# A change to a kernel

A Trainium2 kernel in raw Bass. Each change is traced through the code before it is run; then its result is given, and at the end why.

## The inputs

From the reference program:

~~~python
kernel_name = 'mk_gps_d1_gnn_r8_305a37'
~~~

The reference program's inputs, by name, type and shape:

~~~text
x: float32 [12500, 256]
src: int32 [200000]
dst: int32 [200000]
L0_gnn_weight: float32 [256, 256]
L0_gnn_attn_l: float32 [4, 64]
L0_gnn_attn_r: float32 [4, 64]
L0_mix_Wq: float32 [256, 256]
L0_mix_Wk: float32 [256, 256]
L0_mix_Wv: float32 [256, 256]
L0_mix_Wm: float32 [256, 256]
L0_mix_W1: float32 [512, 512]
L0_mix_W2: float32 [512, 256]
L0_mix_g1: float32 [256]
L0_mix_b1: float32 [256]
L0_mix_g2: float32 [256]
L0_mix_b2: float32 [256]
L0_ffn_sW1: float32 [256, 256]
L0_ffn_sb1: float32 [256]
L0_ffn_sW2: float32 [256, 128]
L0_ffn_sb2: float32 [128]
L0_ffn_sW3: float32 [128, 256]
L0_ffn_sb3: float32 [256]
L0_ffn_eW1: float32 [4, 256, 128]
L0_ffn_eb1: float32 [4, 128]
L0_ffn_eW2: float32 [4, 128, 64]
L0_ffn_eb2: float32 [4, 64]
L0_ffn_eW3: float32 [4, 64, 256]
L0_ffn_eb3: float32 [4, 256]
L0_ffn_gW: float32 [256, 4]
L0_ffn_gb: float32 [4]
~~~

## The kernel

This version passes the check below. Parts that the changes do not touch are left out, as marked.

~~~python
from contextlib import ExitStack
import concourse.bass as bass
from concourse import mybir
F32 = mybir.dt.float32
F32R = mybir.dt.float32r
I32 = mybir.dt.int32
ALU = mybir.AluOpType
ACT = mybir.ActivationFunctionType
AXX = mybir.AxisListType.X
N_NODES = 12500
C = 256
HEADS, HEAD_CH = 4, 64
MIX_HEADS, MIX_CH = 8, 32
EXPERTS, TOPK = 4, 2
LN_EPS, ATT_EPS = 1e-5, 1e-6
P = 128
R = 125
T = 4
GR = R * T
NG = N_NODES // GR
CK = C // P
BANK = 512
XT_W = C + HEADS
XA_W = XT_W + HEADS
KX_W = C + 2
W_AT, W_TOTAL = {}, 0
# ... lines 27 to 30 left out
def gps_layer(nc, A):
    ctx = ExitStack()
    with ctx:
        def sb(name, shape, dt=F32, stack=ctx):
            return stack.enter_context(nc.sbuf_tensor(name, shape, dt))
        sems = {}
        def sem(name):
            if name not in sems:
                sems[name] = ctx.enter_context(nc.semaphore("s_" + name))
            return sems[name]
        def need(eng, name, count):
            if not (isinstance(count, int) and count <= 0):
                eng.wait_ge(sem(name), count)
        table_xt = nc.dram_tensor("table_xt", [N_NODES, XT_W], F32)
        table_al = nc.dram_tensor("table_al", [N_NODES, HEADS], F32)
# ... lines 46 to 63 left out
        b2_bc = sb("b2_bc", [R, C])
# ... lines 65 to 68 left out
        e2_bias = sb("e2_bias", [P, 2])
        gate_bias = sb("gate_bias", [P, 1])
        beats = sb("beats", [R, EXPERTS, 2, EXPERTS])
        neg_half = sb("neg_half", [R, T])
        eps = sb("eps", [R, T])
        gate_rows = sb("gate_rows", [R, T, P])
        rs1 = sb("rs1", [R, T])
        xb = [sb(f"xb{n}", [R, T, C]) for n in range(2)]
        bn = sb("bn", [R, T, 6])
        mv = [sb(f"mv_{n}", [R, T, 2]) for n in "xmyz"]
        rs = [sb(f"rs_{n}", [R, T]) for n in "xmyz"]
        nm = [sb(f"nm_{n}", [R, T]) for n in "xmyz"]
        veps = [sb(f"veps_{n}", [R, T]) for n in "xmyz"]
        nmean = [sb(f"nmean_{n}", [R, T]) for n in "xmyz"]
        LX, LM, LY, LZ = range(4)
        ctx1 = ExitStack()
        w_raw = sb("w_raw", [P, W_TOTAL], stack=ctx1)
        wk_raw = sb("wk_raw", [P, CK, C], stack=ctx1)
        wk_hi = sb("wk_hi", [P, CK, C], F32R, stack=ctx1)
        wk_lo = sb("wk_lo", [P, CK, C], F32R, stack=ctx1)
        wx_raw = sb("wx_raw", [P, CK, XA_W], stack=ctx1)
# ... lines 90 to 102 left out
        xn1 = [sb(f"xn1_{n}", [R, T, C], stack=ctx1) for n in range(2)]
# ... lines 104 to 115 left out
        row_n = sb("row_n", [R, T, C])
        row_z = sb("row_z", [R, T, C])
        base = sb("base", [R, T, C])
        xmid = [sb(f"xmid{n}", [R, T, C]) for n in range(2)]
# ... lines 120 to 134 left out
        e1_lo = sb("e1_lo", [P, 4, GR], F32R)
        s2_hi = sb("s2_hi", [P, GR], F32R)
        s2_lo = sb("s2_lo", [P, GR], F32R)
        relu = [sb(f"relu{n}", [P, 2, GR]) for n in range(3)]
        logits = sb("logits", [P, GR])
        idx = [sb(f"idx{n}", [R, 2, T], I32) for n in range(2)]
        xg = sb("xg", [R, T, XT_W])
        ag = sb("ag", [R, T, HEADS])
        soft = sb("soft", [R, 2, T, 4])
        soft_s = sb("soft_s", [R, 2, T])
        cmpb = sb("cmpb", [R, T, EXPERTS, 2, EXPERTS])
        rank = sb("rank", [R, T, EXPERTS])
        top_e = sb("top_e", [R, T, EXPERTS])
        top_s = sb("top_s", [R, T])
        top_hi = sb("top_hi", [R, T, EXPERTS], F32R)
        gateT = sb("gateT", [P, GR], F32R)
        gnn = sb("gnn", [R, T, HEAD_CH])
        psum = ctx.enter_context(nc.psum_tensor("psum", [P, 8, BANK], F32))
        def colT(b, n=None):
            return psum[:, b, 0:GR] if n is None else psum[:, b:b + n, 0:GR]
        def rowt(b, j, w=C):
            return psum[0:R, b + j // 2, (j % 2) * C:(j % 2) * C + w]
        def rows4(b):
            return psum[0:R, b:b + 2, :].rearrange("p b (j n) -> p (b j) n", j=2)
        def wslice(t, name, chunk, lo=0, n=None):
            at, cols = W_AT[name]
            at += chunk * cols + lo
            return t[:, at:at + (cols if n is None else n)]
        def split_mm(pe, out, w, x, first, last):
            (wh, wl), (xh, xl) = w, x
            pe.matmul(out, wh, xh, start=first, stop=False)
            pe.matmul(out, wh, xl, start=False, stop=False)
            return pe.matmul(out, wl, xh, start=False, stop=last)
        block = ctx.enter_context(nc.Block())
        def steps(eng, step, first, last):
            turns = (last - first) // 2
            with eng.Fori(first, first + 2 * turns, 2) as i:
                step(i, first % 2)
                step(i + 1, (first + 1) % 2)
            for i in range(first + 2 * turns, last):
                step(i, i % 2)
        def dma16(v, par):
            return 16 * (v // 2 + 1) if isinstance(v, int) else 8 * (v - par) + 16
        def load_idx(sp, v, par):
            sp.dma_start(idx[par][:, 0, :], src_rows[v]).then_inc(sem(f"idx{par}"), 16)
            sp.dma_start(idx[par][:, 1, :], dst_rows[v]).then_inc(sem(f"idx{par}"), 16)
        def wr(name, chunks):
            at, cols = W_AT[name]
            return w_raw[:, at:at + chunks * cols].rearrange("p (c n) -> p c n", c=chunks)
        def rows_of(name):
            return A[name].rearrange("(c p) n -> p c n", p=P)
        def column(name):
            return A[name].rearrange("(c p) -> p c", p=P)
# ... lines 188 to 217 left out
        def enter_phase2(eng):
            for name in ("p1_pe", "p1_act", "p1_dve", "p1_pool", "tables"):
                need(eng, name, 1)
        @block.sync
        def _(sp):
            def load_x(v, par, prefix):
                sp.dma_start(xb[par][:], x_rows[v]).then_inc(sem(f"{prefix}{par}"), 16)
            load_x(0, 0, "x")
            for to, of in first_loads:
                sp.dma_start(to, of).then_inc(sem("w_first"), 16)
            load_x(1, 1, "x")
            need(sp, "zeroed", 1)
            for to, of in later_loads:
                sp.dma_start(to, of, allow_slow_non_contiguous=True).then_inc(sem("w_later"), 16)
            def phase1(v, par, more=True):
                if more:
                    need(sp, "xn1", v + 1)
                    load_x(v + 2, par, "x")
                need(sp, "xts", 2 * (v + 1))
                sp.dma_start(xt_rows[v], xts[par][:, :, 0:XT_W]).then_inc(sem(f"tab{par}"), 16)
                sp.dma_start(al_rows[v], xts[par][:, :, XT_W:XA_W]).then_inc(sem(f"tab{par}"), 16)
            steps(sp, phase1, 0, NG - 3)
            for v in range(NG - 3, NG):
                phase1(v, v % 2, more=v + 2 < NG)
            need(sp, "xn1", NG)
            load_x(0, 0, "y")
            load_x(1, 1, "y")
            need(sp, "tab0", 32 * ((NG + 1) // 2))
            need(sp, "tab1", 32 * (NG // 2))
            sp.nop().then_inc(sem("tables"), 1)
            enter_phase2(sp)
            load_idx(sp, 0, 0)
            load_idx(sp, 1, 1)
            def phase2(i, par, a=True, c=True, more=True):
                if a and more:
                    need(sp, "gath", 128 * (i + 1))
                    load_idx(sp, i + 2, par)
                if c:
                    need(sp, "out", i - 1)
                    sp.dma_start(out_rows[i - 2], xmid[par][:]).then_inc(sem(f"st{par}"), 16)
                if a and more:
                    need(sp, "t", i + 1)
                    load_x(i + 2, par, "y")
            phase2(0, 0, c=False)
            phase2(1, 1, c=False)
            steps(sp, phase2, 2, NG - 2)
            for i in range(NG - 2, NG + 2):
                phase2(i, i % 2, a=i < NG, more=False)
            need(sp, "st0", 16 * ((NG + 1) // 2))
            need(sp, "st1", 16 * (NG // 2))
        @block.tensor
        def _(pe):
            def transposes(src, b, done):
                for c in range(CK):
                    for j in range(T):
                        last = pe.transpose(psum[:, b + c, j * R:(j + 1) * R], src[:, j, c * P:(c + 1) * P],
                                            ident[0:R, 0:R])
                last.then_inc(sem(done), 1)
            def tile(t, c, j):
                return t[:, c, j * R:(j + 1) * R]
            def p1_transpose(v, par):
                need(pe, "xn1", v + 1)
                need(pe, "x1T", v)
                transposes(xn1[par], 0, "x1t")
            def p1_k(v, par):
                need(pe, "x1T", v + 1)
                need(pe, "kf", v)
                for j in range(T):
                    for c in range(CK):
                        last = split_mm(pe, rowt(2, j), (tile(x1T_hi[par], c, j), tile(x1T_lo[par], c, j)),
                                        (wk_hi[:, c, :], wk_lo[:, c, :]), c == 0, c == CK - 1)
                last.then_inc(sem("k_mm"), 1)
            def p1_table(v, par, pair):
                need(pe, "xts", 2 * v + pair)
                for j in (2 * pair, 2 * pair + 1):
                    for c in range(CK):
                        last = split_mm(pe, psum[0:R, 4 + j % 2, 0:XA_W],
                                        (tile(x1T_hi[par], c, j), tile(x1T_lo[par], c, j)),
                                        (wx_hi[:, c, :], wx_lo[:, c, :]), c == 0, c == CK - 1)
                last.then_inc(sem("xt_mm"), 1)
            def p1_kx(v, par, pair, first=False, last=False):
                if pair == 0:
                    need(pe, "k_split", v + 1)
                    need(pe, "x_split", v + 1)
                for j in (2 * pair, 2 * pair + 1):
                    for q in range(CK):
                        end = split_mm(pe, psum[:, 6 + q, 0:KX_W],
                                       (k_hi[par][:, j, q * P:(q + 1) * P], k_lo[par][:, j, q * P:(q + 1) * P]),
                                       (xr_hi[par][:, j, :], xr_lo[par][:, j, :]),
                                       first and j == 0, last and j == T - 1)
                if pair == 1:
                    end.then_inc(sem("kx"), 1)
            def phase1(v, par, kx=True, more=True):
                p1_k(v, par)
                if more:
                    p1_transpose(v + 1, 1 - par)
                for pair in range(2):
                    p1_table(v, par, pair)
                    if kx:
                        p1_kx(v - 1, 1 - par, pair, first=isinstance(v, int) and v == 1)
# ... lines 318 to 347 left out
            def w1_part(half, o, b, x):
                for c in range(CK):
                    k = 2 * half + c
                    last = split_mm(pe, colT(b), (wslice(w_hi, "W1", k, o * P, P), wslice(w_lo, "W1", k, o * P, P)),
                                    (x[0][:, c, :], x[1][:, c, :]), k == 0, k == 3)
                return last
            def hidden(name, chunk, o, b, x, n=CK):
                for c in range(n):
                    last = split_mm(pe, colT(b), (wslice(w_hi, name, chunk + c, o * P, P),
                                                  wslice(w_lo, name, chunk + c, o * P, P)),
                                    (x[0][:, c, :], x[1][:, c, :]), c == 0, c == n - 1)
                return last
            def w2_pair(i, pair, c):
                if pair == 0:
                    need(pe, "h_lo", 2 * i)
                if c:
                    need(pe, *(("s1_relu", 2 * (i - 1)), ("e1_relu", 4 * (i - 2) + 1))[pair])
                for j in (2 * pair, 2 * pair + 1):
                    for k in range(4):
                        last = split_mm(pe, rowt(0, j), (tile(h_hi, k, j), tile(h_lo, k, j)),
                                        (wslice(w_hi, "W2", k), wslice(w_lo, "W2", k)), k == 0, k == 3)
                last.then_inc(sem("w2"), 1)
            def phase2(i, par, a=True, b=True, c=True):
                xT, mT, zT = (xT_hi, xT_lo), (mT_hi, mT_lo), (z_hi, z_lo)
                if b:
# ... lines 373 to 501 left out
        def _(act):
            def normalize(out, src, which, done):
                for j in range(T):
                    last = act.activation(out[:, j, :], src(j), ACT.Identity,
                                          bias=nm[which][:, j:j + 1], scale=rs[which][:, j:j + 1])
                last.then_inc(sem(done), 1)
            def p1_norm(v, par):
                need(act, "rs_x1", v + 1)
                need(act, "x1t", v - 1)
                need(act, "x_split", v - 1)
                normalize(xn1[par], lambda j: xb[par][:, j, :], LX, "xn1")
            def p1_copyT(v, par):
                need(act, "x1t", v + 1)
                need(act, "xt_mm", 2 * (v - 1))
                act.activation(x1T_hi[par][:], colT(0, 2), ACT.Copy).then_inc(sem("x1T_hi"), 1)
            def phase1(v, par, more=2):
                need(act, "k_mm", v + 1)
                need(act, "k_split", v)
                act.activation(kf[:], rows4(2), ACT.Exp).then_inc(sem("k_exp"), 1)
                if more >= 1:
                    p1_copyT(v + 1, 1 - par)
                for pair in range(2):
                    need(act, "xt_mm", 2 * v + pair + 1)
                    if pair == 0:
                        need(act, f"tab{par}", 2 * dma16(v - 2, par))
                    act.activation(xts[par][:, 2 * pair:2 * pair + 2, :], psum[0:R, 4:6, 0:XA_W],
                                   ACT.Copy).then_inc(sem("xts"), 1)
                if more >= 2:
                    p1_norm(v + 2, par)
# ... lines 531 to 554 left out
            act.nop().then_inc(sem("p1_act"), 1)
            def relu_split(out, hi, b, bias, count, mm, done):
                need(act, mm, count)
                act.activation(out, colT(b), ACT.Relu, bias=bias)
                act.activation(hi, colT(b), ACT.Relu, bias=bias).then_inc(sem(done), 1)
            def soft_part(a, c):
                return soft[:, 0 if c else 1:2 if a else 1, :, :]
            def phase2(i, par, a=True, b=True, c=True):
# ... lines 563 to 565 left out
                if c:
                    need(act, "rs_z", i - 1)
                    need(act, "zt", i - 2)
                    normalize(row_z, lambda j: xmid[par][:, j, :], LZ, "z_norm")
                if a:
                    need(act, "rs_x", i + 1)
                    if b:
                        need(act, "mt", i)
                    normalize(row_n, lambda j: xb[par][:, j, :], LX, "x_norm")
                if b:
                    need(act, "e2_lo", i - 2)
                for o in range(2):
                    if b:
                        relu_split(relu[0][:, o, :], h_hi[:, o, :], 4 + o, h_bias[:, o:o + 1],
                                   4 * (i - 1) + o + 1, "h_mm", "h_relu")
                    if c and o == 0:
                        need(act, "zt", i - 1)
                        act.activation(z_hi[:], colT(0, 2), ACT.Copy).then_inc(sem("z_hi"), 1)
# ... lines 584 to 605 left out
                if c:
                    for e in range(EXPERTS):
# ... lines 608 to 613 left out
                        if e == 1:
                            need(act, "gates", i - 1)
                            act.activation(top_e[:], soft[:, 0, :, :], ACT.Exp).then_inc(sem("top_exp"), 1)
                if a:
                    need(act, "dt", i + 1)
# ... lines 619 to 639 left out
            enter_phase2(act)
            phase2(0, 0, b=False, c=False)
            phase2(1, 1, c=False)
            phase2(2, 0)
            steps(act, phase2, 3, NG)
            phase2(NG, NG % 2, a=False)
            phase2(NG + 1, (NG + 1) % 2, a=False, b=False)
        @block.vector
        def _(dve):
            tt, ts, stt = dve.tensor_tensor, dve.tensor_scalar, dve.scalar_tensor_tensor
            def stats(tiles, src):
                for j in tiles:
                    dve.bn_stats(bn[:, j, :], src(j))
            def aggregate(which, done):
                dve.drain()
                for j in range(T):
                    last = dve.bn_aggr(mv[which][:, j, :], bn[:, j, :])
                last.then_inc(sem(done), 1)
            def p1_stats(v, par):
                dve.drain()
                need(dve, f"x{par}", dma16(v, par))
                need(dve, "rs_x1", v)
                stats(range(T), lambda j: xb[par][:, j, :])
                aggregate(LX, "mv_x1")
            p1_stats(0, 0)
            need(dve, "w_first", 16 * len(first_loads))
            dve.tensor_copy(wk_hi[:], wk_raw[:])
            for s in range(2):
                tt(attn_prod[:, s, :, :], wx_raw[:, :, 0:C],
                   attn_bc[:, s, :].unsqueeze(1).broadcast_to([P, CK, C]), ALU.mult)
            dve.drain()
            tt(wk_lo[:], wk_raw[:], wk_hi[:], ALU.subtract)
            for s in range(2):
                dve.reduce_sum(wx_raw[:, :, C + HEADS * s:C + HEADS * (s + 1)],
                               attn_prod[:, s, :, :].rearrange("p c (h d) -> p c h d", h=HEADS), AXX)
            dve.drain()
            dve.tensor_copy(wx_hi[:], wx_raw[:])
            dve.drain()
            tt(wx_lo[:], wx_raw[:], wx_hi[:], ALU.subtract).then_inc(sem("w_split1"), 1)
            p1_stats(1, 1)
            def p1_lowT(v, par):
                need(dve, "x1T_hi", v + 1)
                tt(x1T_lo[par][:], colT(0, 2), x1T_hi[par][:], ALU.subtract).then_inc(sem("x1T"), 1)
            def phase1(v, par, more=2):
                if more >= 2:
                    p1_stats(v + 2, par)
                need(dve, "kx", v - 1)
                need(dve, "xn1", v + 1)
                if isinstance(v, int) and v < 2:
                    need(dve, "xr_ones", 1)
                dve.tensor_copy(xr_hi[par][:, :, 0:C], xn1[par][:]).then_inc(sem("xr_hi"), 1)
                need(dve, "k_exp", v + 1)
                ts(kf[:], kf[:], 1.0, None, ALU.min)
                if more >= 1:
                    p1_lowT(v + 1, 1 - par)
                dve.drain()
                stt(kf[:], rows4(2), 1.0, kf[:], ALU.add, ALU.max).then_inc(sem("kf"), 1)
                dve.drain()
                dve.tensor_copy(k_hi[par][:], kf[:]).then_inc(sem("k_hi"), 1)
# ... lines 699 to 703 left out
            def small_constants():
# ... lines 705 to 725 left out
                dve.drain()
                ts(w2_nmean[:], w2_nmean[:], -1.0 / C, None, ALU.mult).then_inc(sem("w2_mean"), 1)
                tt(gate_w[:, :, EXPERTS:2 * EXPERTS], gw_raw[:], gate_w[:, :, 0:EXPERTS], ALU.subtract)
                tt(out_bias[64:64 + EXPERTS + 1, :], ob_raw[64:64 + EXPERTS + 1, :], ob_hi[64:64 + EXPERTS + 1, :],
                   ALU.subtract)
            def second_parts(n):
                need(dve, "w_hi", n + 1)
                lo, hi = plain_parts[n]
                tt(w_lo[:, lo:hi], w_raw[:, lo:hi], w_hi[:, lo:hi], ALU.subtract)
                if n == 1:
                    for k in range(4):
                        stt(wslice(w_lo, "W2", k), wslice(w_raw, "W2", k), w2_nmean[:, k:k + 1],
                            wslice(w_hi, "W2", k), ALU.add, ALU.subtract)
                if n == 2:
                    for c in range(CK):
                        stt(wslice(w_lo, "W1", 2 + c), wslice(w_raw, "W1", 2 + c), g1_col[:, c:c + 1],
                            wslice(w_hi, "W1", 2 + c), ALU.mult, ALU.subtract)
# ... lines 743 to 757 left out
            for q in range(CK):
                last = tt(kvT[:, q, :], psum[:, 4, q * P:(q + 1) * P], head_mask[:], ALU.mult)
            last.then_inc(sem("kvT"), 1)
            second_parts(2)
            need(dve, "g_hi", 1)
            tt(g_lo[:], psum[:, 5, :].rearrange("p (q n) -> p q n", q=CK), g_hi[:],
               ALU.subtract).then_inc(sem("g_split"), 1)
            dve.nop().then_inc(sem("p1_dve"), 1)
            def soft_chain_in(i, a, c):
                lt = psum[0:R, 4, :].rearrange("p (j n) -> p j n", j=T)
                if c:
                    need(dve, "ltt", i - 1)
                    dve.tensor_copy(soft[:, 0, :, :], lt[:, :, EXPERTS:2 * EXPERTS])
                if a:
                    need(dve, "gath", 128 * (i + 1))
                    tt(soft[:, 1, :, :], ag[:], xg[:, :, C:C + HEADS], ALU.add)
                dve.drain()
                if c:
                    tt(soft[:, 0, :, :], lt[:, :, 0:EXPERTS], soft[:, 0, :, :], ALU.add).then_inc(sem("l_read"), 1)
                if a:
                    stt(soft[:, 1, :, :], soft[:, 1, :, :], 0.01, soft[:, 1, :, :], ALU.mult, ALU.max)
                s, m = soft_views(a, c)
                dve.drain()
                dve.reduce_max(m, s, AXX)
                dve.drain()
                tt(s, s, m.unsqueeze(3).broadcast_to(s.shape), ALU.subtract).then_inc(sem("soft_sub"), 1)
            def soft_views(a, c):
                lo, hi = (0 if c else 1), (2 if a else 1)
                return soft[:, lo:hi, :, :], soft_s[:, lo:hi, :]
            def soft_chain_out(i, a, c):
                s, m = soft_views(a, c)
                need(dve, "soft_exp", i + 1)
                dve.reduce_sum(m, s, AXX)
                dve.drain()
                dve.reciprocal(m, m)
                dve.drain()
                last = tt(s, s, m.unsqueeze(3).broadcast_to(s.shape), ALU.mult)
                if c:
                    last.then_inc(sem("gates"), 1)
                dve.drain()
            def compare(i):
                g = soft[:, 0, :, :]
                for n, op in enumerate((ALU.is_ge, ALU.is_gt)):
                    tt(cmpb[:, :, :, n, :], g.unsqueeze(2).broadcast_to([R, T, EXPERTS, EXPERTS]),
                       g.unsqueeze(3).broadcast_to([R, T, EXPERTS, EXPERTS]), op)
                dve.drain()
                cm = cmpb[:].rearrange("p t e n j -> p t (e n j)")
                tt(cm, cm, beats[:].rearrange("p e n j -> p (e n j)").unsqueeze(1).broadcast_to(
                    [R, T, 2 * EXPERTS * EXPERTS]), ALU.mult)
                dve.drain()
                dve.reduce_sum(rank[:], cmpb[:].rearrange("p t e n j -> p t e (n j)"), AXX)
            def top_weights(i):
                dve.drain()
                need(dve, "top_exp", i - 1)
                need(dve, "gt", i - 2)
                stt(top_e[:], rank[:], float(TOPK), top_e[:], ALU.is_lt, ALU.mult)
                dve.drain()
                dve.reduce_sum(top_s[:], top_e[:], AXX)
                dve.drain()
                dve.reciprocal(top_s[:], top_s[:])
                dve.drain()
                tt(top_e[:], top_e[:], top_s[:].unsqueeze(2).broadcast_to([R, T, EXPERTS]), ALU.mult)
                dve.drain()
                dve.tensor_copy(top_hi[:], top_e[:])
                dve.drain()
                for at in (0, 64):
                    dve.tensor_copy(gate_rows[:, :, at:at + EXPERTS], top_hi[:])
                tt(gate_rows[:, :, 32:32 + EXPERTS], top_e[:], top_hi[:], ALU.subtract).then_inc(sem("gate_rows"), 1)
            def one_over_den(i):
                need(dve, "den", i + 1)
                ts(rden[:], psum[0:R, 6, 0:T * MIX_HEADS].rearrange("p (j h) -> p j h", j=T), ATT_EPS, None, ALU.add)
                dve.drain()
                dve.reciprocal(rden[:], rden[:])
                dve.drain()
                dve.tensor_copy(rden_hi[:], rden[:])
                dve.drain()
                dve.tensor_copy(den_rows[:, :, 0:MIX_HEADS], rden_hi[:])
                tt(den_rows[:, :, 32:32 + MIX_HEADS], rden[:], rden_hi[:], ALU.subtract).then_inc(sem("den_rows"), 1)
            def graph_layer(i):
                need(dve, "base", i)
                for h in range(HEADS):
                    for j in range(T):
                        part = xg[:, j, h * HEAD_CH:(h + 1) * HEAD_CH]
                        al = soft[:, 1, j, h:h + 1]
                        if h == 0:
                            last = ts(gnn[:, j, :], part, al, nm[LX][:, j:j + 1], ALU.mult, ALU.add)
                        else:
                            last = stt(gnn[:, j, :], part, al, gnn[:, j, :], ALU.mult, ALU.add)
                    if h == HEADS - 1:
                        last.then_inc(sem("gnn"), 1)
                    dve.drain()
            def phase2(i, par, a=True, b=True, c=True):
                if b:
                    need(dve, "mT_hi", i)
                    tt(mT_lo[:], colT(0, 2), mT_hi[:], ALU.subtract).then_inc(sem("mT"), 1)
                if a:
                    dve.drain()
                    need(dve, f"y{par}", dma16(i, par))
                    need(dve, "rs_x", i)
                    stats(range(T), lambda j: xb[par][:, j, :])
                    aggregate(LX, "mv_x")
                if c:
                    need(dve, "z_hi", i - 1)
                    tt(z_lo[:], colT(0, 2), z_hi[:], ALU.subtract).then_inc(sem("zT"), 1)
                if a:
                    need(dve, "xT_hi", i + 1)
                    tt(xT_lo[:], colT(2, 2), xT_hi[:], ALU.subtract).then_inc(sem("xT"), 1)
                if a or c:
                    soft_chain_in(i, a, c)
                    soft_chain_out(i, a, c)
                if c:
                    compare(i)
                if a:
                    need(dve, "q_exp", i + 1)
                    ts(qf[:], qf[:], 1.0, None, ALU.min)
                    dve.drain()
                    stt(qf[:], colT(6, 2), 1.0, qf[:], ALU.add, ALU.max).then_inc(sem("q"), 1)
                if c:
                    top_weights(i)
                if a:
                    one_over_den(i)
                    graph_layer(i)
                if b:
                    need(dve, "w2", 2 * i - 1)
                    need(dve, "rs_y", i - 1)
                    stats((0, 1), lambda j: rowt(0, j))
                if a:
                    need(dve, "dx", i + 1)
                    tt(qf[:], qf[:], colT(6, 2), ALU.mult).then_inc(sem("q_den"), 1)
                if b:
                    need(dve, "w2", 2 * i)
                    stats((2, 3), lambda j: rowt(0, j))
                    aggregate(LY, "mv_y")
                if a:
                    need(dve, "qz_hi", i + 1)
                    tt(z_lo[:], qf[:], z_hi[:], ALU.subtract).then_inc(sem("qz"), 1)
                if b:
                    need(dve, "rs_y", i)
                    need(dve, f"st{1 - par}", dma16(i - 3, 1 - par))
                    for j in range(T):
                        last = stt(xmid[1 - par][:, j, :], rowt(0, j), rs[LY][:, j:j + 1], g2_bc[:],
                                   ALU.mult, ALU.mult)
                    last.then_inc(sem("y"), 1)
                if c:
                    need(dve, "e2_relu", 2 * (i - 1))
                    need(dve, "gb", i - 1)
                    tt(relu[0][:], relu[0][:], colT(4, 2), ALU.mult).then_inc(sem("e2g"), 1)
                if a:
                    dve.drain()
                    need(dve, "rs_m", i)
                    for pair in range(2):
                        need(dve, "m_mm", 2 * i + pair + 1)
                        stats((2 * pair, 2 * pair + 1), lambda j: rowt(6, j))
                    aggregate(LM, "mv_m")
                if c:
                    need(dve, "e2_hi", i - 1)
                    tt(h_lo[:, 0:2, :], relu[0][:], h_hi[:, 0:2, :], ALU.subtract).then_inc(sem("e2_lo"), 1)
                if b:
                    dve.drain()
                    need(dve, "base", i)
                    tt(xmid[1 - par][:], xmid[1 - par][:], base[:], ALU.add).then_inc(sem("xmid"), 1)
                    dve.drain()
                    need(dve, "rs_z", i - 1)
                    stats(range(T), lambda j: xmid[1 - par][:, j, :])
                    aggregate(LZ, "mv_z")
                if a:
                    dve.drain()
                    for j in range(T):
                        last = stt(base[:, j, :], xb[par][:, j, :], rs1[:, j:j + 1], b2_bc[:], ALU.mult, ALU.add)
                    last.then_inc(sem("t"), 1)
                if c:
                    need(dve, "out_mm", i - 1)
                    tt(xmid[par][:], xmid[par][:], rows4(2), ALU.add).then_inc(sem("out"), 1)
            enter_phase2(dve)
            need(dve, "masks", 1)
            phase2(0, 0, b=False, c=False)
            phase2(1, 1, c=False)
            phase2(2, 0)
            steps(dve, phase2, 3, NG)
            phase2(NG, NG % 2, a=False)
            phase2(NG + 1, (NG + 1) % 2, a=False, b=False)
        @block.gpsimd
        def _(pool):
            ptt, pts = pool.tensor_tensor, pool.tensor_scalar
            def rstd(which, mvs, count, done, plus_one=False):
                need(pool, mvs, count)
                ptt(veps[which][:], mv[which][:, :, 1], eps[:], ALU.add)
                pts(nmean[which][:], mv[which][:, :, 0], -1.0, None, ALU.mult)
                pool.drain()
                ptt(rs[which][:], veps[which][:], neg_half[:], ALU.pow)
                pool.drain()
                if plus_one:
                    pts(rs1[:], rs[which][:], 1.0, None, ALU.add)
                ptt(nm[which][:], nmean[which][:], rs[which][:], ALU.mult).then_inc(sem(done), 1)
            pool.memset(ident[:], 0.0)
            pool.memset(neg_half[:], -0.5)
            pool.memset(eps[:], LN_EPS)
            pool.drain()
            pool.affine_select(out=ident[:], in_=ident[:], compare_op=ALU.not_equal, fill=1.0, base=0,
                               pattern=[[-1, P]], channel_multiplier=1).then_inc(sem("ident"), 1)
            rstd(LX, "mv_x1", 1, "rs_x1")
            pool.memset(ew2_raw, 0.0)
            pool.memset(gate_bias[:], 0.0)
            pool.memset(gate_w[:].bitcast(F32), 0.0)
            pool.memset(out_bias[:].bitcast(F32), 0.0).then_inc(sem("zeroed"), 1)
            for n in range(2):
                pool.memset(xr_hi[n][:, :, C:C + 1].bitcast(F32), 1.0)
                pool.memset(xr_hi[n][:, :, C + 1:C + 2].bitcast(F32), 0.0)
                last = pool.memset(xr_lo[n][:, :, C:C + 2].bitcast(F32), 0.0)
            last.then_inc(sem("xr_ones"), 1)
            def p1_rstd(v):
                need(pool, "xn1", v)
                rstd(LX, "mv_x1", v + 1, "rs_x1")
            def phase1(v, par, more=True):
                if more:
                    p1_rstd(v + 2)
                need(pool, "xr_hi", v + 1)
                need(pool, "kx", v - 1)
                ptt(xr_lo[par][:, :, 0:C], xn1[par][:], xr_hi[par][:, :, 0:C], ALU.subtract).then_inc(sem("x_split"), 1)
                need(pool, "k_hi", v + 1)
                ptt(k_lo[par][:], kf[:], k_hi[par][:], ALU.subtract).then_inc(sem("k_split"), 1)
            p1_rstd(1)
            phase1(0, 0)
            pool.memset(beats[:], 1.0)
            pool.memset(gate_rows[:], 0.0)
            pool.memset(den_rows[:], 0.0)
            pool.drain()
            for at in (0, 64):
                pool.memset(gate_rows[:, :, at + EXPERTS:at + EXPERTS + 1], 1.0)
            for n, sign in ((0, 1), (1, -1)):
                last = pool.affine_select(out=beats[:, :, n, :], in_=beats[:, :, n, :], compare_op=ALU.is_gt, fill=0.0,
                                          base=0, pattern=[[sign, EXPERTS], [-sign, EXPERTS]], channel_multiplier=0)
            last.then_inc(sem("masks"), 1)
            phase1(1, 1)
            steps(pool, phase1, 2, NG - 3)
            for v in range(NG - 3, NG):
                phase1(v, v % 2, more=v + 2 < NG)
            pool.nop().then_inc(sem("p1_pool"), 1)
            def low(out, src, hi, done):
                ptt(out, src, hi, ALU.subtract).then_inc(sem(done), 1)
            def phase2(i, par, a=True, b=True, c=True):
                if a:
                    need(pool, f"idx{par}", 2 * dma16(i, par))
                    need(pool, "t", i)
                    need(pool, "gnn", i)
                    rstd(LX, "mv_x", i + 1, "rs_x", plus_one=True)
                    for j in range(T):
                        pool.indirect_dma_start(xg[:, j, :], None, table_xt.ap(), bass.IndirectOffsetOnAxis(
                            idx[par][:, 1, j:j + 1], 0)).then_inc(sem("gath"), 16)
                        pool.indirect_dma_start(ag[:, j, :], None, table_al.ap(), bass.IndirectOffsetOnAxis(
                            idx[par][:, 0, j:j + 1], 0)).then_inc(sem("gath"), 16)
                if b:
                    for n in range(2):
                        need(pool, "h_relu", 4 * (i - 1) + 2 * n + 2)
                        low(h_lo[:, 2 * n:2 * n + 2, :], relu[n][:], h_hi[:, 2 * n:2 * n + 2, :], "h_lo")
                if c:
                    need(pool, "s1_relu", 2 * (i - 1))
                    low(s1_lo[:], relu[2][:], s1_hi[:], "s1_lo")
                if b:
                    need(pool, "t", i)
                    need(pool, "gnn", i)
                    bv = base[:].rearrange("p j (h d) -> p j h d", h=HEADS)
                    ptt(bv, bv, gnn[:].unsqueeze(2).broadcast_to([R, T, HEADS, HEAD_CH]),
                        ALU.add).then_inc(sem("base"), 1)
                if c:
                    for n in range(2):
                        need(pool, "e1_relu", 4 * (i - 2) + 2 * n + 2)
                        low(e1_lo[:, 2 * n:2 * n + 2, :], relu[n][:], e1_hi[:, 2 * n:2 * n + 2, :], "e1_lo")
                if b:
                    need(pool, "y", i - 1)
                    rstd(LY, "mv_y", i, "rs_y")
                if c:
                    need(pool, "s2_relu", i - 1)
                    low(s2_lo[:], relu[2][:, 0, :], s2_hi[:], "s2_lo")
                if a:
                    need(pool, "m_norm", i)
                    rstd(LM, "mv_m", i + 1, "rs_m")
                if b:
                    need(pool, "z_norm", i - 1)
                    rstd(LZ, "mv_z", i, "rs_z")
            enter_phase2(pool)
            phase2(0, 0, b=False, c=False)
            phase2(1, 1, c=False)
            phase2(2, 0)
            steps(pool, phase2, 3, NG)
            phase2(NG, NG % 2, a=False)
            phase2(NG + 1, (NG + 1) % 2, a=False, b=False)
_INS = ["x", "src", "dst", "L0_gnn_weight", "L0_gnn_attn_l", "L0_gnn_attn_r", "L0_mix_Wq", "L0_mix_Wk", "L0_mix_Wv",
        "L0_mix_Wm", "L0_mix_W1", "L0_mix_W2", "L0_mix_g1", "L0_mix_b1", "L0_mix_g2", "L0_mix_b2", "L0_ffn_sW1",
        "L0_ffn_sb1", "L0_ffn_sW2", "L0_ffn_sb2", "L0_ffn_sW3", "L0_ffn_sb3", "L0_ffn_eW1", "L0_ffn_eb1",
        "L0_ffn_eW2", "L0_ffn_eb2", "L0_ffn_eW3", "L0_ffn_eb3", "L0_ffn_gW", "L0_ffn_gb"]
def kernel(**inputs):
# ... lines 1050 to 1054 left out
    for name in _INS:
        a = np.ascontiguousarray(inputs[name])
        arrays[f"in_{name}"] = a
        aps[name] = nc.dram_tensor(f"in_{name}", a.shape, mybir.dt.from_np(a.dtype), kind="ExternalInput").ap()
    aps["out"] = nc.dram_tensor("out_0", (N_NODES, C), F32, kind="ExternalOutput").ap()
# ... lines 1060 to 1063 left out
~~~

## The check

Each version is built for the chip and then run in the instruction-level simulator with its race detector on. The run must end, and the outputs must be finite and agree with the reference within bounds. A version can fail by a data race, a semaphore race, a deadlock, NaN or inf, wrong values, a read of memory that it has not written, or a refusal by the build. The simulator fills memory that was never written with NaN and refuses most reads of bytes that still belong to an earlier tile.

## Change 1, to the kernel above

~~~diff
--- before.py
+++ after.py
@@ -72,15 +72,15 @@
         neg_half = sb("neg_half", [R, T])
         eps = sb("eps", [R, T])
         gate_rows = sb("gate_rows", [R, T, P])
-        rs1 = sb("rs1", [R, T])
+        rs1 = [sb(f"rs1_{n}", [R, T]) for n in range(2)]
         xb = [sb(f"xb{n}", [R, T, C]) for n in range(2)]
         bn = sb("bn", [R, T, 6])
-        mv = [sb(f"mv_{n}", [R, T, 2]) for n in "xmyz"]
-        rs = [sb(f"rs_{n}", [R, T]) for n in "xmyz"]
-        nm = [sb(f"nm_{n}", [R, T]) for n in "xmyz"]
-        veps = [sb(f"veps_{n}", [R, T]) for n in "xmyz"]
-        nmean = [sb(f"nmean_{n}", [R, T]) for n in "xmyz"]
-        LX, LM, LY, LZ = range(4)
+        mv = [sb(f"mv_{n}", [R, T, 2]) for n in "xmyzv"]
+        rs = [sb(f"rs_{n}", [R, T]) for n in "xmyzv"]
+        nm = [sb(f"nm_{n}", [R, T]) for n in "xmyzv"]
+        veps = [sb(f"veps_{n}", [R, T]) for n in "xmyzv"]
+        nmean = [sb(f"nmean_{n}", [R, T]) for n in "xmyzv"]
+        LX, LM, LY, LZ = (0, 4), 1, 2, 3
         ctx1 = ExitStack()
         w_raw = sb("w_raw", [P, W_TOTAL], stack=ctx1)
         wk_raw = sb("wk_raw", [P, CK, C], stack=ctx1)
@@ -138,8 +138,8 @@
         relu = [sb(f"relu{n}", [P, 2, GR]) for n in range(3)]
         logits = sb("logits", [P, GR])
         idx = [sb(f"idx{n}", [R, 2, T], I32) for n in range(2)]
-        xg = sb("xg", [R, T, XT_W])
-        ag = sb("ag", [R, T, HEADS])
+        xg = [sb(f"xg{n}", [R, T, XT_W]) for n in range(2)]
+        ag = [sb(f"ag{n}", [R, T, HEADS]) for n in range(2)]
         soft = sb("soft", [R, 2, T, 4])
         soft_s = sb("soft_s", [R, 2, T])
         cmpb = sb("cmpb", [R, T, EXPERTS, 2, EXPERTS])
@@ -509,7 +509,7 @@
                 need(act, "rs_x1", v + 1)
                 need(act, "x1t", v - 1)
                 need(act, "x_split", v - 1)
-                normalize(xn1[par], lambda j: xb[par][:, j, :], LX, "xn1")
+                normalize(xn1[par], lambda j: xb[par][:, j, :], LX[par], "xn1")
             def p1_copyT(v, par):
                 need(act, "x1t", v + 1)
                 need(act, "xt_mm", 2 * (v - 1))
@@ -571,7 +571,7 @@
                     need(act, "rs_x", i + 1)
                     if b:
                         need(act, "mt", i)
-                    normalize(row_n, lambda j: xb[par][:, j, :], LX, "x_norm")
+                    normalize(row_n, lambda j: xb[par][:, j, :], LX[par], "x_norm")
                 if b:
                     need(act, "e2_lo", i - 2)
                 for o in range(2):
@@ -658,9 +658,9 @@
             def p1_stats(v, par):
                 dve.drain()
                 need(dve, f"x{par}", dma16(v, par))
-                need(dve, "rs_x1", v)
+                need(dve, "rs_x1", v - 1)
                 stats(range(T), lambda j: xb[par][:, j, :])
-                aggregate(LX, "mv_x1")
+                aggregate(LX[par], "mv_x1")
             p1_stats(0, 0)
             need(dve, "w_first", 16 * len(first_loads))
             dve.tensor_copy(wk_hi[:], wk_raw[:])
@@ -763,14 +763,14 @@
             tt(g_lo[:], psum[:, 5, :].rearrange("p (q n) -> p q n", q=CK), g_hi[:],
                ALU.subtract).then_inc(sem("g_split"), 1)
             dve.nop().then_inc(sem("p1_dve"), 1)
-            def soft_chain_in(i, a, c):
+            def soft_chain_in(i, par, a, c):
                 lt = psum[0:R, 4, :].rearrange("p (j n) -> p j n", j=T)
                 if c:
                     need(dve, "ltt", i - 1)
                     dve.tensor_copy(soft[:, 0, :, :], lt[:, :, EXPERTS:2 * EXPERTS])
                 if a:
                     need(dve, "gath", 128 * (i + 1))
-                    tt(soft[:, 1, :, :], ag[:], xg[:, :, C:C + HEADS], ALU.add)
+                    tt(soft[:, 1, :, :], ag[par][:], xg[par][:, :, C:C + HEADS], ALU.add)
                 dve.drain()
                 if c:
                     tt(soft[:, 0, :, :], lt[:, :, 0:EXPERTS], soft[:, 0, :, :], ALU.add).then_inc(sem("l_read"), 1)
@@ -833,29 +833,32 @@
                 dve.drain()
                 dve.tensor_copy(den_rows[:, :, 0:MIX_HEADS], rden_hi[:])
                 tt(den_rows[:, :, 32:32 + MIX_HEADS], rden[:], rden_hi[:], ALU.subtract).then_inc(sem("den_rows"), 1)
-            def graph_layer(i):
-                need(dve, "base", i)
+            def x_stats(v, par):
+                dve.drain()
+                need(dve, f"y{par}", dma16(v, par))
+                need(dve, "rs_x", v - 1)
+                stats(range(T), lambda j: xb[par][:, j, :])
+                aggregate(LX[par], "mv_x")
+            def graph_layer(v, par):
+                dve.drain()
+                need(dve, "base", v)
                 for h in range(HEADS):
                     for j in range(T):
-                        part = xg[:, j, h * HEAD_CH:(h + 1) * HEAD_CH]
+                        part = xg[par][:, j, h * HEAD_CH:(h + 1) * HEAD_CH]
                         al = soft[:, 1, j, h:h + 1]
                         if h == 0:
-                            last = ts(gnn[:, j, :], part, al, nm[LX][:, j:j + 1], ALU.mult, ALU.add)
+                            last = ts(gnn[:, j, :], part, al, nm[LX[par]][:, j:j + 1], ALU.mult, ALU.add)
                         else:
                             last = stt(gnn[:, j, :], part, al, gnn[:, j, :], ALU.mult, ALU.add)
                     if h == HEADS - 1:
                         last.then_inc(sem("gnn"), 1)
                     dve.drain()
-            def phase2(i, par, a=True, b=True, c=True):
+            def phase2(i, par, a=True, b=True, c=True, more=True):
                 if b:
                     need(dve, "mT_hi", i)
                     tt(mT_lo[:], colT(0, 2), mT_hi[:], ALU.subtract).then_inc(sem("mT"), 1)
-                if a:
-                    dve.drain()
-                    need(dve, f"y{par}", dma16(i, par))
-                    need(dve, "rs_x", i)
-                    stats(range(T), lambda j: xb[par][:, j, :])
-                    aggregate(LX, "mv_x")
+                if b:
+                    graph_layer(i - 1, 1 - par)
                 if c:
                     need(dve, "z_hi", i - 1)
                     tt(z_lo[:], colT(0, 2), z_hi[:], ALU.subtract).then_inc(sem("zT"), 1)
@@ -863,7 +866,7 @@
                     need(dve, "xT_hi", i + 1)
                     tt(xT_lo[:], colT(2, 2), xT_hi[:], ALU.subtract).then_inc(sem("xT"), 1)
                 if a or c:
-                    soft_chain_in(i, a, c)
+                    soft_chain_in(i, par, a, c)
                     soft_chain_out(i, a, c)
                 if c:
                     compare(i)
@@ -876,7 +879,8 @@
                     top_weights(i)
                 if a:
                     one_over_den(i)
-                    graph_layer(i)
+                if a and more:
+                    x_stats(i + 1, 1 - par)
                 if b:
                     need(dve, "w2", 2 * i - 1)
                     need(dve, "rs_y", i - 1)
@@ -923,31 +927,33 @@
                 if a:
                     dve.drain()
                     for j in range(T):
-                        last = stt(base[:, j, :], xb[par][:, j, :], rs1[:, j:j + 1], b2_bc[:], ALU.mult, ALU.add)
+                        last = stt(base[:, j, :], xb[par][:, j, :], rs1[par][:, j:j + 1], b2_bc[:], ALU.mult, ALU.add)
                     last.then_inc(sem("t"), 1)
                 if c:
                     need(dve, "out_mm", i - 1)
                     tt(xmid[par][:], xmid[par][:], rows4(2), ALU.add).then_inc(sem("out"), 1)
             enter_phase2(dve)
             need(dve, "masks", 1)
+            x_stats(0, 0)
             phase2(0, 0, b=False, c=False)
             phase2(1, 1, c=False)
             phase2(2, 0)
-            steps(dve, phase2, 3, NG)
+            steps(dve, phase2, 3, NG - 1)
+            phase2(NG - 1, (NG - 1) % 2, more=False)
             phase2(NG, NG % 2, a=False)
             phase2(NG + 1, (NG + 1) % 2, a=False, b=False)
         @block.gpsimd
         def _(pool):
             ptt, pts = pool.tensor_tensor, pool.tensor_scalar
-            def rstd(which, mvs, count, done, plus_one=False):
+            def rstd(which, mvs, count, done, plus_one=None):
                 need(pool, mvs, count)
                 ptt(veps[which][:], mv[which][:, :, 1], eps[:], ALU.add)
                 pts(nmean[which][:], mv[which][:, :, 0], -1.0, None, ALU.mult)
                 pool.drain()
                 ptt(rs[which][:], veps[which][:], neg_half[:], ALU.pow)
                 pool.drain()
-                if plus_one:
-                    pts(rs1[:], rs[which][:], 1.0, None, ALU.add)
+                if plus_one is not None:
+                    pts(plus_one[:], rs[which][:], 1.0, None, ALU.add)
                 ptt(nm[which][:], nmean[which][:], rs[which][:], ALU.mult).then_inc(sem(done), 1)
             pool.memset(ident[:], 0.0)
             pool.memset(neg_half[:], -0.5)
@@ -955,7 +961,7 @@
             pool.drain()
             pool.affine_select(out=ident[:], in_=ident[:], compare_op=ALU.not_equal, fill=1.0, base=0,
                                pattern=[[-1, P]], channel_multiplier=1).then_inc(sem("ident"), 1)
-            rstd(LX, "mv_x1", 1, "rs_x1")
+            rstd(LX[0], "mv_x1", 1, "rs_x1")
             pool.memset(ew2_raw, 0.0)
             pool.memset(gate_bias[:], 0.0)
             pool.memset(gate_w[:].bitcast(F32), 0.0)
@@ -965,18 +971,18 @@
                 pool.memset(xr_hi[n][:, :, C + 1:C + 2].bitcast(F32), 0.0)
                 last = pool.memset(xr_lo[n][:, :, C:C + 2].bitcast(F32), 0.0)
             last.then_inc(sem("xr_ones"), 1)
-            def p1_rstd(v):
-                need(pool, "xn1", v)
-                rstd(LX, "mv_x1", v + 1, "rs_x1")
+            def p1_rstd(v, par):
+                need(pool, "xn1", v - 1)
+                rstd(LX[par], "mv_x1", v + 1, "rs_x1")
             def phase1(v, par, more=True):
                 if more:
-                    p1_rstd(v + 2)
+                    p1_rstd(v + 2, par)
                 need(pool, "xr_hi", v + 1)
                 need(pool, "kx", v - 1)
                 ptt(xr_lo[par][:, :, 0:C], xn1[par][:], xr_hi[par][:, :, 0:C], ALU.subtract).then_inc(sem("x_split"), 1)
                 need(pool, "k_hi", v + 1)
                 ptt(k_lo[par][:], kf[:], k_hi[par][:], ALU.subtract).then_inc(sem("k_split"), 1)
-            p1_rstd(1)
+            p1_rstd(1, 1)
             phase1(0, 0)
             pool.memset(beats[:], 1.0)
             pool.memset(gate_rows[:], 0.0)
@@ -993,19 +999,20 @@
             for v in range(NG - 3, NG):
                 phase1(v, v % 2, more=v + 2 < NG)
             pool.nop().then_inc(sem("p1_pool"), 1)
+            def rs_of_x(v, par):
+                need(pool, f"idx{par}", 2 * dma16(v, par))
+                need(pool, "t", v - 1)
+                need(pool, "gnn", v - 1)
+                rstd(LX[par], "mv_x", v + 1, "rs_x", plus_one=rs1[par])
+            def gathers(v, par, tiles):
+                for j in tiles:
+                    pool.indirect_dma_start(xg[par][:, j, :], None, table_xt.ap(), bass.IndirectOffsetOnAxis(
+                        idx[par][:, 1, j:j + 1], 0)).then_inc(sem("gath"), 16)
+                    pool.indirect_dma_start(ag[par][:, j, :], None, table_al.ap(), bass.IndirectOffsetOnAxis(
+                        idx[par][:, 0, j:j + 1], 0)).then_inc(sem("gath"), 16)
             def low(out, src, hi, done):
                 ptt(out, src, hi, ALU.subtract).then_inc(sem(done), 1)
-            def phase2(i, par, a=True, b=True, c=True):
-                if a:
-                    need(pool, f"idx{par}", 2 * dma16(i, par))
-                    need(pool, "t", i)
-                    need(pool, "gnn", i)
-                    rstd(LX, "mv_x", i + 1, "rs_x", plus_one=True)
-                    for j in range(T):
-                        pool.indirect_dma_start(xg[:, j, :], None, table_xt.ap(), bass.IndirectOffsetOnAxis(
-                            idx[par][:, 1, j:j + 1], 0)).then_inc(sem("gath"), 16)
-                        pool.indirect_dma_start(ag[:, j, :], None, table_al.ap(), bass.IndirectOffsetOnAxis(
-                            idx[par][:, 0, j:j + 1], 0)).then_inc(sem("gath"), 16)
+            def phase2(i, par, a=True, b=True, c=True, more=True):
                 if b:
                     for n in range(2):
                         need(pool, "h_relu", 4 * (i - 1) + 2 * n + 2)
@@ -1023,12 +1030,17 @@
                     for n in range(2):
                         need(pool, "e1_relu", 4 * (i - 2) + 2 * n + 2)
                         low(e1_lo[:, 2 * n:2 * n + 2, :], relu[n][:], e1_hi[:, 2 * n:2 * n + 2, :], "e1_lo")
+                if a and more:
+                    rs_of_x(i + 1, 1 - par)
+                    gathers(i + 1, 1 - par, (0, 1))
                 if b:
                     need(pool, "y", i - 1)
                     rstd(LY, "mv_y", i, "rs_y")
                 if c:
                     need(pool, "s2_relu", i - 1)
                     low(s2_lo[:], relu[2][:, 0, :], s2_hi[:], "s2_lo")
+                if a and more:
+                    gathers(i + 1, 1 - par, (2, 3))
                 if a:
                     need(pool, "m_norm", i)
                     rstd(LM, "mv_m", i + 1, "rs_m")
@@ -1036,10 +1048,13 @@
                     need(pool, "z_norm", i - 1)
                     rstd(LZ, "mv_z", i, "rs_z")
             enter_phase2(pool)
+            rs_of_x(0, 0)
+            gathers(0, 0, range(T))
             phase2(0, 0, b=False, c=False)
             phase2(1, 1, c=False)
             phase2(2, 0)
-            steps(pool, phase2, 3, NG)
+            steps(pool, phase2, 3, NG - 1)
+            phase2(NG - 1, (NG - 1) % 2, more=False)
             phase2(NG, NG % 2, a=False)
             phase2(NG + 1, (NG + 1) % 2, a=False, b=False)
 _INS = ["x", "src", "dst", "L0_gnn_weight", "L0_gnn_attn_l", "L0_gnn_attn_r", "L0_mix_Wq", "L0_mix_Wk", "L0_mix_Wv",
~~~

### Trace

**Step 1. The hunks in order.**
- `rs1` becomes two buffers. `mv`, `rs`, `nm`, `veps`, `nmean` gain a fifth member, and `LX` becomes `(0, 4)`.
- `xg` and `ag` become pairs.
- ACT `p1_norm` and the phase 2 `row_n` normalize index `LX[par]`.
- DVE `p1_stats` waits `rs_x1 >= v - 1` instead of `v`.
- `soft_chain_in` takes `par` and reads `ag[par]`, `xg[par]`.
- `x_stats(v, par)` is new. `graph_layer` takes `(v, par)` and gains a leading drain.
- In DVE `phase2`, the x statistics of tile i leave the start and `graph_layer(i - 1)` runs there. `x_stats(i + 1)` follows `one_over_den(i)`. `base` uses `rs1[par]`, and the driver peels the first statistics and tile NG-1.
- Pool: `plus_one` becomes a buffer, and `p1_rstd` waits `xn1 >= v - 1`. `rs_of_x(i+1)` and `gathers(i+1)` move into phase2(i), split around `rs_y` and `s2_lo`. The driver is peeled likewise.

**Step 2. Phase 1 statistics.** For tile v, `mv[LX[par]]` was last read by Pool for tile v-2, whose increment brings `rs_x1` to v-1, which is the new wait. `rs`/`nm` for tile v were last read by ACT for tile v-2, bringing `xn1` to v-1; that is the wait in `p1_rstd`. Trips: v=1 waits 0; v=2 waits 1; v=24 waits 23. `bn` is still single, but `p1_stats` opens with `dve.drain()`. Closed.

**Step 3. Can the gathers of tile i+1 fill DVE's wait for tile i?** Each tile adds 8 x 16 = 128. DVE waits `gath >= 128 * (i + 1)`. Pool issues `gathers(i+1)` only after `rstd(..., "mv_x", i+2)`. That count comes from `x_stats(i+1)`, which stands after `soft_chain_in(i)` on DVE. So `gath` has reached 128(i+1) before any newer increment is issued. i=0: gathers(1) need `mv_x >= 2`, after DVE saw 128. i=23: gathers(24) need 25, after DVE saw 3072. SP's identical wait is met by the same increments. Closed by the `mv_x` wait.

**Step 4. Overwrites of `xg`, `ag`.** gathers(i+1) write set 1-par, last read by `graph_layer(i-1)` and `soft_chain_in(i-1)`. `need(pool, "gnn", v - 1)` with v=i+1 demands gnn >= i, the increment of graph_layer(i-1). At i=1: gnn >= 1, tile 0's. Closed.

**Step 5. Index tiles.** Tile v waits `2 * dma16(v, par)`: v=0 gives 32, v=2 gives 64, v=24 gives 416, or 13 loads of 32. In the loop starting at 3, the first body passes v=i+1 with parity 0, so 8(i+1)+16 is doubled; i=3 gives 96, the third even load. SP rewrites `idx[par]` only after tile i's gathers are complete. Closed.

**Step 6. Normalization values.** rs_of_x(i+1) overwrites `nm`, `rs`, `rs1` of tile i-1. The `nm` reader graph_layer(i-1) is covered by gnn >= i and the `rs1` reader by `t >= i`. ACT's `row_n` read of tile i-1 precedes the `xT_hi` that DVE awaited in phase2(i-1). `x_stats(i+1)` writes `mv` after `rs_x >= i`, tile i-1's. Closed.

**Step 7. `soft`, `gnn`, `base`.** graph_layer(i-1) reads `soft[:, 1]` before `soft_chain_in(i)` rewrites it, with a drain after each head. `need(dve, "base", v)` with v=i-1 waits for Pool's read of tile i-2's `gnn`. Pool adds with t >= i and gnn >= i. DVE rewrites `base` only after its own `base >= i` wait and the add into `xmid`. Closed.

**Step 8. Is there a cycle?** DVE phase2(i) needs gnn for nobody before its own graph_layer(i-1). Pool reaches rs_of_x(i+1) after `h_lo`, `s1_lo`, `base`, `e1_lo`, then needs mv_x >= i+2, given before DVE asks for `w2`. DVE's `rs_y` waits before then concern older tiles. x_stats(i+1) needs y data loaded by SP in phase2(i-1), after `t >= i`, `gath >= 128i` and `out >= i-2`, all produced by phase2(i-1). ACT's rs_x >= i+1 is produced in Pool phase2(i-1), while Pool's later `m_norm >= i` and `z_norm >= i-1` there ask one less and concern earlier work. `s2_lo` stood behind `rs_y` already. Parts of PE and ACT phase2 are left out and are not guessed at; the printed waits show no cycle.

**Step 9. Ends of the loop.** NG=25. `steps(3, 24)` does ten pairs, 3 to 22, then 23; tile 24 is peeled with `more=False`. Statistics run for 0 plus 1..24, 25 in all; gathers likewise. graph_layer runs in phases 1..25, giving gnn=25, the value Pool needs at i=25. Closed.

**Step 10. `bn` is still one buffer.** x_stats(i+1) ends with `bn_aggr` reading `bn`. When b holds, next come `need(dve, "w2", 2 * i - 1)`, `need(dve, "rs_y", i - 1)` and `stats((0, 1), ...)`, writing `bn[:, 0:2]`. Formerly graph_layer's final drain stood there. First at i=1. Neither wait implies that the new `bn_aggr` ended. So does the later write overtake the earlier read? This is write-after-read on one engine. The Trainium skill, in its VectorE page, states that the queue is strict FIFO and that the next operation does not start until the pipe has emptied; its warning concerns read-after-write. The later write therefore cannot precede the earlier read. The reads of the new `bn` by `aggregate(LY)` have their own drain. It closes on the machine; whether the detector demands a drain here remains the residual risk.

**Step 11. Other removed drains.** `qf` written before `top_weights` is read after `one_over_den`, which drains. `mv` goes to Pool by semaphore. At i=24 no x_stats stands before the Y statistics. Closed.

**Step 12. Operands and space.** New buffers have the old shapes and dtypes, and start at partition 0. Growth is about 4.4 KiB per partition; the total cannot be formed with allocations left out.

**Step 13. Weighing.** Every doubled buffer has a matching relaxed wait. The riskiest cross-engine access is the early gather, closed by `mv_x` and `gnn >= v - 1`. The remaining doubt is the undrained `bn` reuse, which would appear as a data race. The forecast is a pass with moderate confidence.

Verdict before the run: it passes the check (chance of passing: 60 in 100).

### Result

The version failed with a data race.

~~~text
RaceCondition: Single-core race (core 0)
WRITE(bn) without proper synchronization with prior op READ(bn) which is DVE instruction #457, but this WRITE is only synchronized with DVE instructions through #456.
Prior Instruction I-3378 : DVE BNStatsAggregate out=[dt.float32@mv_x_set:[[8, 125], [1, 2]]] in=[dt.float32@bn_set:[[24, 125], [1, 6]]] 
Current Instruction I-3383 : DVE BNStats wait:S[s_w2]>=1 out=[dt.float32@bn_set:[[24, 125], [1, 6]]] in=[dt.float32@psum_set:[[4096, 125], [1, 256]]] 
~~~

## Trying a fix

Step 10 found this fault and left it as a residual risk. At i=1, the read #457 is a `bn_aggr` of `x_stats(2, 0)`, and the write waiting for `s_w2>=1` is `stats((0, 1), ...)`. Synchronization reaches only #456. A drain between them is required; `x_stats` and the other statistics already open behind one.

~~~diff
--- before.py
+++ after.py
@@ -883,4 +883,5 @@
                     x_stats(i + 1, 1 - par)
                 if b:
+                    dve.drain()
                     need(dve, "w2", 2 * i - 1)
                     need(dve, "rs_y", i - 1)
~~~

The drain puts every `bn_aggr` of `x_stats(i + 1)` before the Y statistics write `bn`, at every i with b. The M and Z statistics, `p1_stats` and `x_stats` already have drains in front. No semaphore count or buffer changes, and a drain waits only for DVE's own earlier work, so it adds no cycle. The run stopped at tile 1, so a later race or a stall through left-out PE and ACT lines may still be hidden. Chance of passing: 86 in 100.

The patched version passed the check.

The run confirms that this race is gone and that no second fault was hidden; the patched version was not run on a chip. The patch cures the fault by ordering. VectorE gives up overlap between the last `bn_aggr` and later work. The drain also stands at i=24 and i=25, where no `x_stats` precedes it. "A drain between them is required" is too strong: separate `bn` buffers for X and Y would also remove the conflict.

## Why change 1 failed

The deciding rule comes from the detector's message: queue order on VectorE does not order a write after an earlier read. Before the change, several drains stood between the X statistics and the Y statistics, the final drain of `graph_layer` being only the last of them; the change put `x_stats` behind them all. The drain inside `aggregate` stands before its own reads, so it does not cover them.

Harm on a chip is unclear. The Trainium skill calls the queue strict FIFO on its PSUM page, but its VectorE page says that an instruction not held starts earlier. The stale case measured there is read-after-write; it does not settle this one.

The trace in hindsight. Step 10 found the pair but closed it wrongly. It took "the next operation does not start until the pipe has emptied" as unconditional, leaving out the VectorE page's exception for instructions that are not held. It also credited the strict FIFO statement to that page; it stands on the PSUM and TensorE pages. It then ranked the checker's view as a residual risk. The printed code pointed the other way: drains stand before the phase 1, X, M and Z statistics. Only the Y statistics had lost theirs, and the patched version restores it.

One smaller error. Step 12's growth is 4160 + 64 + 16 + 32 + 64 = 4336 bytes per partition, about 4.2 KiB, not 4.4. It does not affect the result.

To carry over. When a block is moved away from between two users of one scratch buffer on VectorE, check that a drain, or a wait that implies the last read has ended, still stands between that read and the next write (here `w2 >= 1` was emitted and did not help), since this race detector does not accept queue order for write-after-read.
